# A change to a kernel

A Trainium2 kernel in Tile for eight cores. Each change is traced through the code before it is run; then its result is given, and at the end why.

## The inputs

From the reference program:

~~~python
kernel_name = 'mk_seq_postln_d1_jaxref_r4_20a0b9'
_drawn_inputs = setup_float32
def setup_float32(seed: int=0):
    np.random.seed(seed)
    _w = jnp.asarray
    def _L0_attn_setup():
        import jax, jax.numpy as jnp
        import numpy as np
        HIDDEN = 512
        KEY = 512
        EPS = 1e-05
        key = jax.random.key(0)
        k1, k2, k3 = jax.random.split(key, 3)
        B, S = (4, 512)
        x = jax.random.normal(k1, (B, S, HIDDEN), dtype=jnp.float32)
        bq = 1.0 / np.sqrt(HIDDEN)
        qkv = jax.random.uniform(k2, (HIDDEN, KEY * 3), minval=-bq, maxval=bq, dtype=jnp.float32)
        bo = 1.0 / np.sqrt(KEY)
        o_proj = jax.random.uniform(k3, (KEY, HIDDEN), minval=-bo, maxval=bo, dtype=jnp.float32)
        gamma = jnp.ones((HIDDEN,), dtype=jnp.float32)
        beta = jnp.zeros((HIDDEN,), dtype=jnp.float32)
        return {'x': x, 'qkv': qkv, 'o_proj': o_proj, 'gamma': gamma, 'beta': beta}
    _L0_attn_in = _L0_attn_setup()
    def _L0_ffn_setup():
        import jax, jax.numpy as jnp
        import numpy as np
        TOP_K = 2
        key = jax.random.key(0)
        ks = jax.random.split(key, 5)
        B, S, D, INTER, E = (4, 512, 512, 512, 8)
        x = jax.random.normal(ks[0], (B, S, D), dtype=jnp.float32)
        w1 = jax.random.normal(ks[1], (INTER, D), dtype=jnp.float32) * (1.0 / np.sqrt(D))
        w3 = jax.random.normal(ks[2], (INTER, INTER), dtype=jnp.float32) * (1.0 / np.sqrt(INTER))
        w2 = jax.random.normal(ks[3], (D, INTER), dtype=jnp.float32) * (1.0 / np.sqrt(INTER))
        wr = jax.random.normal(ks[4], (E, D), dtype=jnp.float32) * (1.0 / np.sqrt(D))
        return {'x': x, 'w1': w1, 'w3': w3, 'w2': w2, 'wr': wr}
    _L0_ffn_in = _L0_ffn_setup()
    _d = {'L0_attn_x': _L0_attn_in['x'], 'L0_attn_qkv': _L0_attn_in['qkv'], 'L0_attn_o_proj': _L0_attn_in['o_proj'], 'L0_attn_gamma': _L0_attn_in['gamma'], 'L0_attn_beta': _L0_attn_in['beta'], 'L0_ffn_w1': _L0_ffn_in['w1'], 'L0_ffn_w3': _L0_ffn_in['w3'], 'L0_ffn_w2': _L0_ffn_in['w2'], 'L0_ffn_wr': _L0_ffn_in['wr']}
    _x0 = _d['L0_attn_x']
    _d['L0_attn_x'] = jax.random.normal(jax.random.fold_in(jax.random.key(0), 1), (4, 2048, 512), dtype=_x0.dtype)
    del _x0
    return _d
def setup_float32(seed=0):
    import zlib
    import numpy as np
    out = dict(_drawn_inputs(seed))
    spreads = {'L0_attn_gamma': (1.0, 0.6), 'L0_attn_beta': (0.0, 0.504)}
    factors = {'L0_attn_qkv': 3.067, 'L0_attn_o_proj': 2.912, 'L0_ffn_w1': 8.0, 'L0_ffn_wr': 8.0}
    for name, (base, spread) in spreads.items():
        noise = np.random.default_rng([zlib.crc32(name.encode()), seed]).standard_normal(out[name].shape)
        drawn = base * np.exp(spread * noise) if base else spread * noise
        out[name] = jnp.asarray(drawn.astype(out[name].dtype))
    for name, factor in factors.items():
        out[name] = (out[name] * factor).astype(out[name].dtype)
    return out
def setup_inputs():
    return {k: jnp.asarray(v).astype(jnp.bfloat16) for k, v in setup_float32(0).items()}
~~~

## The kernel

This version passes the check below. Lines that stand in the diff are not repeated here, as marked.

~~~python
# ... lines 1 to 7 stand in the diff
BF16 = mybir.dt.bfloat16
# ... lines 9 to 25 stand in the diff
    nc = tc.nc
    out = outs[0]
    x = ins["L0_attn_x"]
    qkv, wo = ins["L0_attn_qkv"], ins["L0_attn_o_proj"]
    gam, bet = ins["L0_attn_gamma"], ins["L0_attn_beta"]
    w1, w3, w2, wr = (ins["L0_ffn_" + n] for n in ("w1", "w3", "w2", "wr"))
# ... lines 32 to 92 stand in the diff
                for ci in range(2):
# ... lines 94 to 190 stand in the diff
            ss = []
            for c in range(nch):
                lo, hi = c * 512, min(nk, c * 512 + 512)
                s = ps_s.tile([P, 512], F32, name="s")
                last = c == nch - 1
                for b in range(4):
                    nc.tensor.matmul(s[:, 0:hi - lo], lhsT=yT[:, b, j * P:(j + 1) * P], rhs=zT[:, b, lo:hi],
                                     start=b == 0, stop=b == 3 and not last)
                if last:
                    nc.tensor.matmul(s[:, hi - lo - 256:hi - lo], lhsT=ident[:], rhs=mask[:],
# ... lines 201 to 288 stand in the diff
            nc.vector.tensor_tensor(df[:], m8[:, :, 0], m8[:, :, 1], ALU.subtract)
            th = sm.tile([P, 4], F32, name="th")
            nc.scalar.activation(th[:], df[:], ACT.Tanh, scale=0.5)
            gg = sm.tile([P, 4, 2], F32, name="gg")
            nc.vector.tensor_scalar(gg[:, :, 0], th[:], 0.5, 0.5, ALU.mult, ALU.add)
            nc.vector.tensor_scalar(gg[:, :, 1], th[:], -0.5, 0.5, ALU.mult, ALU.add)
            oh = sm.tile([P, 2, 4, 8], F32, name="oh")
            for k in range(2):
# ... lines 297 to 366 stand in the diff
~~~

## The check

Each version is built for the chip and then run in the instruction-level simulator with its race detector on. The run must end, and the outputs must be finite and agree with the reference within bounds. A version can fail by a data race, a semaphore race, a deadlock, NaN or inf, wrong values, a read of memory that it has not written, or a refusal by the build. The simulator fills memory that was never written with NaN and refuses most reads of bytes that still belong to an earlier tile. Tile gives a tile its slot at its first write; tiles of one tag take their slots in the order in which the code first writes them, while other ready work may be reordered; a deadlock over slots is found when the kernel is built.

## Change 1, to the kernel above

~~~diff
--- before.py
+++ after.py
@@ -1,7 +1,7 @@
 import math
+from contextlib import ExitStack
 import numpy as np
 import concourse.bass as bass
-import concourse.tile as tile
 from concourse import masks, mybir
 from concourse.libnrt import get_dma_mask_from_physical, logical_to_physical_core_id
 F32 = mybir.dt.float32
@@ -9,17 +9,25 @@
 ACT = mybir.ActivationFunctionType
 ALU = mybir.AluOpType
 AX = mybir.AxisListType
+ENG = mybir.EngineType
 P = 128
 NS = 8
 EPS = 1e-5
 NEG = -1e30
+CHIP = [list(range(8))]
 def input_shard_spec():
-    return {"L0_attn_x": (("core_a", "core_b"), None, None)}
+    blk = ("hbm", ("core_a", "core_b"))
+    return {
+        "L0_attn_x": (("core_a", "core_b"), None, None),
+        "L0_attn_o_proj": (None, "hbm"),
+        "L0_ffn_w1": blk,
+        "L0_ffn_w3": blk,
+        "L0_ffn_w2": blk,
+    }
 def _mask_table():
     t = np.zeros((2, P, 2 * P), np.float32)
     s = np.arange(P)
-    tri = np.where(s[None, :] <= s[:, None], 0.0, NEG)
-    t[:, :, :P] = tri
+    t[:, :, :P] = np.where(s[None, :] <= s[:, None], 0.0, NEG)
     t[0, :, P:] = NEG
     return t
 def kernel(tc, ins, outs):
@@ -32,61 +40,88 @@
     isq = 1.0 / math.sqrt(512.0)
     table = nc.inline_tensor(_mask_table(), name="mask_table")
     par_sp = nc.sync.partition_id() % 2
-    par_pool = nc.gpsimd.partition_id() % 2
-    from contextlib import ExitStack
+    pid_pool = nc.gpsimd.partition_id()
     with ExitStack() as st:
         const = st.enter_context(tc.sbuf_pool(name="const", bufs=1))
-        wk = st.enter_context(tc.sbuf_pool(name="wk", bufs=3))
+        wk = st.enter_context(tc.sbuf_pool(name="wk", bufs=2))
         sm = st.enter_context(tc.sbuf_pool(name="sm", bufs=4))
+        dr = st.enter_context(tc.tile_pool(name="dr", bufs=1, space=bass.MemoryType.DRAM))
         ps_s = st.enter_context(tc.psum_pool(name="ps_s", bufs=4))
         ps_t = st.enter_context(tc.psum_pool(name="ps_t", bufs=2))
         ps_m = st.enter_context(tc.psum_pool(name="ps_m", bufs=2))
         ident = const.tile([P, P], BF16, name="ident")
         masks.make_identity(nc, ident[:])
+        nhalf = const.tile([P, 4], F32, name="nhalf")
+        nc.gpsimd.memset(nhalf[:], -0.5)
+        wqk = const.tile([P, 4, 1024], BF16, name="wqk")
+        qv = qkv.rearrange("(b p) n -> p b n", p=P)
+        xs = const.tile([P, 16, 512], BF16, name="xs")
+        xr = x[0].rearrange("(j two q) f -> two q j f", two=2, q=P)
+        xd = xs[:].rearrange("p (j two) f -> p two j f", two=2)
+        def xload(w, j0, n):
+            sel = par_sp if w == 0 else 1 - par_sp
+            nc.sync.dma_start(xd[:, w, j0:j0 + n, :],
+                              xr[bass.ds(sel, 1), :, j0:j0 + n, :].rearrange("o q j f -> q (o j) f"))
+        nc.scalar.dma_start(wqk[:, :, 0:512], qv[:, :, 0:512])
+        xload(0, 0, 2)
+        xload(1, 0, 2)
+        nc.scalar.dma_start(wqk[:, :, 512:1024], qv[:, :, 512:1024])
+        g4 = const.tile([P, 4], BF16, name="g4")
+        b4 = const.tile([P, 4], BF16, name="b4")
+        nc.scalar.dma_start(g4[:], gam.rearrange("(b p) -> p b", p=P))
+        nc.scalar.dma_start(b4[:], bet.rearrange("(b p) -> p b", p=P))
+        xload(0, 2, 2)
+        xload(1, 2, 2)
+        wvn = const.tile([P, 512], BF16, name="wvn")
+        nc.gpsimd.dma_start(wvn[:], qkv.rearrange("(b p) n -> b p n", p=P)[bass.ds(pid_pool // 2, 1), :, 1024:1536]
+                            .rearrange("o p n -> p (o n)"))
+        won = const.tile([P, 4, 256], BF16, name="won")
+        nc.scalar.dma_start(won[:], wo.rearrange("(b p) n -> p b n", p=P))
+        wn = const.tile([P, 3, 2, P], BF16, name="wn")
+        for k, w in enumerate((w1, w3, w2)):
+            nc.scalar.dma_start(wn[:, k], w.rearrange("(b p) n -> p b n", p=P))
         mask = const.tile([P, 2 * P], BF16, name="mask")
-        nc.gpsimd.dma_start(mask[:], table[bass.ds(par_pool, 1)].rearrange("o p f -> p (o f)"))
-        nhalf = const.tile([P, NS], F32, name="nhalf")
-        nc.gpsimd.memset(nhalf[:], -0.5)
+        nc.gpsimd.dma_start(mask[:], table[bass.ds(pid_pool % 2, 1)].rearrange("o p f -> p (o f)"))
+        xload(0, 4, 2)
+        xload(1, 4, 2)
+        xload(0, 6, 2)
+        xload(1, 6, 2)
+        wrs = const.tile([8, 512], BF16, name="wrs")
+        nc.scalar.dma_start(wrs[:], wr[:, :])
         iota8 = const.tile([P, 8], F32, name="iota8")
         nc.gpsimd.iota(iota8[:], [[1, 8]], base=0, channel_multiplier=0,
                        allow_small_or_imprecise_dtypes=True)
         frecv = const.tile([P, 8, 32], F32, name="frecv")
         nc.gpsimd.memset(frecv[:], 0.0)
-        wqkv = const.tile([P, 4, 1536], BF16, name="wqkv")
-        qv = qkv.rearrange("(b p) n -> p b n", p=P)
-        nc.scalar.dma_start(wqkv[:, :, 0:512], qv[:, :, 0:512])
-        nc.sync.dma_start(wqkv[:, :, 512:1024], qv[:, :, 512:1024])
-        g4 = const.tile([P, 4], BF16, name="g4")
-        b4 = const.tile([P, 4], BF16, name="b4")
-        nc.scalar.dma_start(g4[:], gam.rearrange("(b p) -> p b", p=P))
-        nc.scalar.dma_start(b4[:], bet.rearrange("(b p) -> p b", p=P))
-        xs = const.tile([P, 16, 512], BF16, name="xs")
-        xr = x[0].rearrange("(j two q) f -> two q j f", two=2, q=P)
-        xd = xs[:].rearrange("p (j two) f -> p two j f", two=2)
-        for h in range(4):
-            js = slice(2 * h, 2 * h + 2)
-            nc.sync.dma_start(xd[:, 0, js, :], xr[bass.ds(par_sp, 1), :, js, :].rearrange("o q j f -> q (o j) f"))
-            nc.sync.dma_start(xd[:, 1, js, :], xr[bass.ds(1 - par_sp, 1), :, js, :].rearrange("o q j f -> q (o j) f"))
-        nc.scalar.dma_start(wqkv[:, :, 1024:1536], qv[:, :, 1024:1536])
-        wos = const.tile([P, 4, 512], BF16, name="wos")
-        nc.scalar.dma_start(wos[:], wo.rearrange("(b p) n -> p b n", p=P))
-        wn = {}
-        for nme, w in (("w1", w1), ("w3", w3), ("w2", w2)):
-            wn[nme] = const.tile([P, 4, 512], BF16, name="n_" + nme)
-            nc.sync.dma_start(wn[nme][:], w.rearrange("(b p) n -> p b n", p=P))
-        wrs = const.tile([8, 512], BF16, name="wrs")
-        nc.sync.dma_start(wrs[:], wr[:, :])
         gf = const.tile([P, 4], F32, name="gf")
-        nc.vector.tensor_copy(gf[:], g4[:])
         gs = const.tile([P, 4], F32, name="gs")
-        nc.vector.tensor_scalar(gs[:], g4[:], isq, None, ALU.mult)
-        evac_i = [0]
-        def evac(o, i):
-            evac_i[0] += 1
-            if evac_i[0] % 2:
-                nc.scalar.copy(o, i)
-            else:
-                nc.vector.tensor_copy(o, i)
+        wqT = const.tile([P, 4, 512], BF16, name="wqT")
+        wkT = const.tile([P, 4, 512], BF16, name="wkT")
+        mm = const.tile([P, 4, 512], BF16, name="mm")
+        dsb = const.tile([P, 4], BF16, name="dsb")
+        csb = const.tile([P, 4], F32, name="csb")
+        zs = const.tile([P, 16, 512], BF16, name="zs")
+        zT = const.tile([P, 4, 2048], BF16, name="zT")
+        yT = const.tile([P, 4, 1024], BF16, name="yT")
+        wsh = const.tile([P, 4, 256], BF16, name="wsh")
+        wall = const.tile([P, 8, 4, 256], BF16, name="wall")
+        wvT = const.tile([P, 4, P], BF16, name="wvT")
+        bbc = const.tile([P, 4, P], BF16, name="bbc")
+        bo = const.tile([P, 512], F32, name="bo")
+        xb = const.tile([P, NS, 512], F32, name="xb")
+        x1 = const.tile([P, NS, 512], BF16, name="x1")
+        x1T = const.tile([P, 4, NS * P], BF16, name="x1T")
+        ot = const.tile([P, NS, 512], BF16, name="ot")
+        wrT = const.tile([P, 4, 8], BF16, name="wrT")
+        gate = const.tile([P, NS, 8], BF16, name="gate")
+        lgs = const.tile([P, NS, 8], F32, name="lgs")
+        h1 = const.tile([P, 4, NS * P], BF16, name="h1")
+        fs = const.tile([P, 32], F32, name="fs")
+        recv = dr.tile([NS, 7, P, 512], BF16, name="recv")
+        def wfull(k, b):
+            return wall[:, 2 * b:2 * b + 2, k, :]
+        def wcols(k, b, c):
+            return wall[:, 2 * b + c // 2, k, (c % 2) * P:(c % 2 + 1) * P]
         def transpose512(dst, src):
             for c2 in range(2):
                 pt = ps_t.tile([P, 2, 4, P], BF16, name="pt")
@@ -94,97 +129,73 @@
                     for b in range(4):
                         c = 2 * c2 + ci
                         nc.tensor.transpose(pt[:, ci, b, :], src[:, b, c * P:(c + 1) * P], ident[:])
-                evac(dst[:, 2 * c2:2 * c2 + 2, :], pt[:].rearrange("p a b q -> p a (b q)"))
-        wqT = const.tile([P, 4, 512], BF16, name="wqT")
-        wkT = const.tile([P, 4, 512], BF16, name="wkT")
-        transpose512(wqT, wqkv[:, :, 0:512])
-        transpose512(wkT, wqkv[:, :, 512:1024])
-        mm = const.tile([P, 4, 512], BF16, name="mm")
-        for i in range(4):
-            pm = ps_m.tile([P, 512], F32, name="pm")
+                nc.scalar.copy(dst[:, 2 * c2:2 * c2 + 2, :], pt[:].rearrange("p a b q -> p a (b q)"))
+        def fold_qk():
+            for i in range(4):
+                pm = ps_m.tile([P, 512], F32, name="pm")
+                for k in range(4):
+                    nc.tensor.matmul(pm[:], lhsT=wqT[:, k, i * P:(i + 1) * P], rhs=wkT[:, k, :],
+                                     start=k == 0, stop=k == 3)
+                nc.scalar.activation(mm[:, i, :], pm[:], ACT.Identity, scale=gs[:, i:i + 1])
+        def fold_c():
+            pd = ps_s.tile([P, 4], F32, name="s")
             for k in range(4):
-                nc.tensor.matmul(pm[:], lhsT=wqT[:, k, i * P:(i + 1) * P], rhs=wkT[:, k, :],
-                                 start=k == 0, stop=k == 3)
-            nc.scalar.activation(mm[:, i, :], pm[:], ACT.Identity, scale=gs[:, i:i + 1])
-        pd = ps_m.tile([P, 4], F32, name="pm")
-        for k in range(4):
-            for i in range(4):
-                nc.tensor.matmul(pd[:, k:k + 1], lhsT=wqkv[:, i, k * P:(k + 1) * P], rhs=b4[:, i:i + 1],
-                                 start=i == 0, stop=i == 3)
-        dsb = const.tile([P, 4], BF16, name="dsb")
-        nc.vector.tensor_scalar(dsb[:], pd[:], isq, None, ALU.mult)
-        pc = ps_m.tile([P, 4], F32, name="pm")
-        for j in range(4):
-            for k in range(4):
-                nc.tensor.matmul(pc[:, j:j + 1], lhsT=wkT[:, k, j * P:(j + 1) * P], rhs=dsb[:, k:k + 1],
-                                 start=k == 0, stop=k == 3)
-        csb = const.tile([P, 4], F32, name="csb")
-        nc.vector.tensor_tensor(csb[:], pc[:], gf[:], ALU.mult)
-        zs = const.tile([P, 16, 512], BF16, name="zs")
-        zT = const.tile([P, 4, 2048], BF16, name="zT")
-        yT = const.tile([P, 4, 1024], BF16, name="yT")
-        def rstd_pow(o, var, n):
-            nc.gpsimd.tensor_scalar(o, var, EPS, None, ALU.add)
-            nc.gpsimd.tensor_tensor(o, o, nhalf[:, 0:n], ALU.pow)
-        def ln1(h):
+                for i in range(4):
+                    nc.tensor.matmul(pd[:, k:k + 1], lhsT=wqk[:, i, k * P:(k + 1) * P], rhs=b4[:, i:i + 1],
+                                     start=i == 0, stop=i == 3)
+            nc.vector.tensor_scalar(dsb[:], pd[:], isq, None, ALU.mult)
+            pc = ps_s.tile([P, 4], F32, name="s")
+            for j in range(4):
+                for k in range(4):
+                    nc.tensor.matmul(pc[:, j:j + 1], lhsT=wkT[:, k, j * P:(j + 1) * P], rhs=dsb[:, k:k + 1],
+                                     start=k == 0, stop=k == 3)
+            nc.vector.tensor_tensor(csb[:], pc[:], gf[:], ALU.mult)
+        def prep_blocks():
+            pt = ps_t.tile([P, 4, P], BF16, name="pt")
+            for v in range(4):
+                nc.tensor.transpose(pt[:, v, :], wvn[:, v * P:(v + 1) * P], ident[:])
+            nc.scalar.copy(wvT[:], pt[:])
+            pt = ps_t.tile([P, 3, 2, P], BF16, name="pt")
+            for k in range(3):
+                for b in range(2):
+                    nc.tensor.transpose(pt[:, k, b, :], wn[:, k, b, :], ident[:])
+            nc.scalar.copy(wsh[:, 1:4, :], pt[:].rearrange("p k b q -> p k (b q)"))
+            pw = ps_m.tile([P, 256], F32, name="pm")
+            for v in range(4):
+                nc.tensor.matmul(pw[:], lhsT=wvT[:, v, :], rhs=won[:, v, :], start=v == 0, stop=v == 3)
+            nc.scalar.copy(wsh[:, 0, :], pw[:])
+        mvs = {}
+        def ln_stats(h):
             mv = sm.tile([P, 4, 2], F32, name="mv")
             rs = sm.tile([P, 4], F32, name="rs")
             for t in range(4):
                 stt = sm.tile([P, 6], F32, name="stt")
                 nc.vector.bn_stats(stt[:], xs[:, 4 * h + t, :])
                 nc.vector.bn_aggr(mv[:, t, :], stt[:])
-            rstd_pow(rs[:], mv[:, :, 1], 4)
+            nc.gpsimd.tensor_scalar(rs[:], mv[:, :, 1], EPS, None, ALU.add)
+            nc.gpsimd.tensor_tensor(rs[:], rs[:], nhalf[:], ALU.pow)
+            mvs[h] = (mv, rs)
+        def ln_z(h):
+            mv, rs = mvs[h]
             for t in range(4):
                 nc.vector.tensor_scalar(zs[:, 4 * h + t, :], xs[:, 4 * h + t, :], mv[:, t, 0:1], rs[:, t:t + 1],
                                         ALU.subtract, ALU.mult)
-            for j in (2 * h, 2 * h + 1):
-                pt = ps_t.tile([P, 4, 2, P], BF16, name="pt")
-                for t in range(2):
-                    for b in range(4):
-                        nc.tensor.transpose(pt[:, b, t, :], zs[:, 2 * j + t, b * P:(b + 1) * P], ident[:])
-                evac(zT[:, :, j * 256:(j + 1) * 256], pt[:].rearrange("p b t q -> p b (t q)"))
+        def z_transpose(j):
+            pt = ps_t.tile([P, 4, 2, P], BF16, name="pt")
+            for t in range(2):
+                for b in range(4):
+                    nc.tensor.transpose(pt[:, b, t, :], zs[:, 2 * j + t, b * P:(b + 1) * P], ident[:])
+            nc.scalar.copy(zT[:, :, j * 256:(j + 1) * 256], pt[:].rearrange("p b t q -> p b (t q)"))
         def yproj(g):
             for jb in range(4):
-                py = ps_m.tile([P, 512], F32, name="pm")
+                py = ps_m.tile([P, 256], F32, name="pm")
                 for i in range(4):
-                    rhs = zT[:, i, g * 1024:(g + 1) * 1024].rearrange("p (j w q) -> p j w q", w=2, q=P)[:, :, 0, :]
+                    rhs = zT[:, i, g * 512:(g + 1) * 512].rearrange("p (j w q) -> p j w q", w=2, q=P)[:, :, 0, :]
                     nc.tensor.matmul(py[:], lhsT=mm[:, i, jb * P:(jb + 1) * P], rhs=rhs, start=i == 0, stop=i == 3)
-                nc.scalar.activation(yT[:, jb, g * 512:(g + 1) * 512], py[:], ACT.Identity,
+                nc.scalar.activation(yT[:, jb, g * 256:(g + 1) * 256], py[:], ACT.Identity,
                                      scale=gf[:, jb:jb + 1], bias=csb[:, jb:jb + 1])
-        ln1(0)
-        ln1(1)
-        yproj(0)
-        ln1(2)
-        ln1(3)
-        yproj(1)
-        wvT = const.tile([P, 4, 512], BF16, name="wvT")
-        transpose512(wvT, wqkv[:, :, 1024:1536])
-        wvo = const.tile([P, 4, 512], BF16, name="wvo")
-        for i in range(4):
-            pm = ps_m.tile([P, 512], F32, name="pm")
-            for k in range(4):
-                nc.tensor.matmul(pm[:], lhsT=wvT[:, k, i * P:(i + 1) * P], rhs=wos[:, k, :],
-                                 start=k == 0, stop=k == 3)
-            nc.scalar.activation(wvo[:, i, :], pm[:], ACT.Identity, scale=gf[:, i:i + 1])
-        pe = ps_m.tile([P, 4], F32, name="pm")
-        for k in range(4):
-            for i in range(4):
-                nc.tensor.matmul(pe[:, k:k + 1], lhsT=wqkv[:, i, 1024 + k * P:1024 + (k + 1) * P],
-                                 rhs=b4[:, i:i + 1], start=i == 0, stop=i == 3)
-        ebc = const.tile([P, 4, P], BF16, name="ebc")
-        nc.vector.tensor_copy(ebc[:], pe[:].unsqueeze(2).to_broadcast([P, 4, P]))
-        pb = ps_m.tile([P, 512], F32, name="pm")
-        for k in range(4):
-            nc.tensor.matmul(pb[:], lhsT=ebc[:, k, :], rhs=wos[:, k, :], start=k == 0, stop=k == 3)
-        bo = const.tile([P, 512], F32, name="bo")
-        nc.vector.tensor_copy(bo[:], pb[:])
-        x1 = const.tile([P, NS, 512], BF16, name="x1")
-        x1T = const.tile([P, 4, NS * P], BF16, name="x1T")
-        ot = const.tile([P, NS, 512], BF16, name="ot")
-        def attention(j):
-            xb = wk.tile([P, 512], F32, name="xb")
-            nc.gpsimd.tensor_scalar(xb[:], xs[:, 2 * j, :], 2.0, None, ALU.mult)
-            nc.gpsimd.tensor_tensor(xb[:], xb[:], bo[:], ALU.add)
+        S = {}
+        def scores(j):
             nk = (2 * j + 2) * P
             nch = (nk + 511) // 512
             mx = sm.tile([P, 4], F32, name="mx")
@@ -201,88 +212,88 @@
                                      start=False, stop=True)
                 nc.vector.reduce_max(mx[:, c:c + 1], s[:, 0:hi - lo], axis=AX.X)
                 ss.append((s, lo, hi))
+            S[j] = dict(ss=ss, mx=mx, nch=nch)
+        def expo(j):
+            d = S[j]
+            nch = d["nch"]
             nm = sm.tile([P, 1], F32, name="nm")
-            nc.vector.tensor_reduce(nm[:], mx[:, 0:nch], axis=AX.X, op=ALU.max, negate=True)
+            nc.vector.tensor_reduce(nm[:], d["mx"][:, 0:nch], axis=AX.X, op=ALU.max, negate=True)
             pr = wk.tile([P, 2048], BF16, name="pr")
             l4 = sm.tile([P, 4], F32, name="l4")
-            for c, (s, lo, hi) in enumerate(ss):
+            for c, (s, lo, hi) in enumerate(d["ss"]):
                 nc.scalar.activation(pr[:, lo:hi], s[:, 0:hi - lo], ACT.Exp, bias=nm[:], scale=1.0,
                                      accum_out=l4[:, c:c + 1])
-            ls = sm.tile([P, 1], F32, name="ls")
-            nc.vector.reduce_sum(ls[:], l4[:, 0:nch], axis=AX.X)
-            ri = sm.tile([P, 1], F32, name="ri")
-            nc.vector.reciprocal(ri[:], ls[:])
+            d.update(pr=pr, l4=l4)
+        def ptrans(j):
+            d = S[j]
             prT = wk.tile([P, 16, P], BF16, name="prT")
             nt = 2 * j + 2
             for t0 in range(0, nt, 8):
                 n = min(8, nt - t0)
                 pt = ps_t.tile([P, 8, P], BF16, name="pt")
                 for t in range(n):
-                    nc.tensor.transpose(pt[:, t, :], pr[:, (t0 + t) * P:(t0 + t + 1) * P], ident[:])
-                evac(prT[:, t0:t0 + n, :], pt[:, 0:n, :])
+                    nc.tensor.transpose(pt[:, t, :], d["pr"][:, (t0 + t) * P:(t0 + t + 1) * P], ident[:])
+                if t0 == 0:
+                    nc.vector.tensor_copy(prT[:, t0:t0 + n, :], pt[:, 0:n, :])
+                else:
+                    nc.scalar.copy(prT[:, t0:t0 + n, :], pt[:, 0:n, :])
+            d["prT"] = prT
+        def av(j):
+            d = S[j]
+            nt = 2 * j + 2
             po = ps_m.tile([P, 4, P], F32, name="pm")
             for b in range(4):
                 for t in range(nt):
-                    nc.tensor.matmul(po[:, b, :], lhsT=zs[:, t, b * P:(b + 1) * P], rhs=prT[:, t, :],
+                    nc.tensor.matmul(po[:, b, :], lhsT=zs[:, t, b * P:(b + 1) * P], rhs=d["prT"][:, t, :],
                                      start=t == 0, stop=t == nt - 1)
+            ls = sm.tile([P, 1], F32, name="ls")
+            nc.vector.reduce_sum(ls[:], d["l4"][:, 0:d["nch"]], axis=AX.X)
+            ri = sm.tile([P, 1], F32, name="ri")
+            nc.vector.reciprocal(ri[:], ls[:])
             oT = wk.tile([P, 4, P], BF16, name="oT")
-            evac(oT[:], po[:])
+            nc.vector.tensor_tensor(oT[:], po[:], gf[:].unsqueeze(2).to_broadcast([P, 4, P]), ALU.mult)
+            d.update(oT=oT, ri=ri)
+        def wvo(j):
+            d = S[j]
             pu = ps_m.tile([P, 512], F32, name="pm")
             for b in range(4):
-                nc.tensor.matmul(pu[:], lhsT=oT[:, b, :], rhs=wvo[:, b, :], start=b == 0, stop=b == 3)
+                nc.tensor.matmul(pu[:], lhsT=d["oT"][:, b, :], rhs=wfull(0, b), start=b == 0, stop=b == 3)
             u = wk.tile([P, 512], F32, name="u")
-            nc.vector.scalar_tensor_tensor(u[:], pu[:], ri[:], xb[:], ALU.mult, ALU.add)
+            nc.vector.scalar_tensor_tensor(u[:], pu[:], d["ri"][:], xb[:, j, :], ALU.mult, ALU.add)
             stt = sm.tile([P, 6], F32, name="stt")
             mv = sm.tile([P, 2], F32, name="mv2")
             nc.vector.bn_stats(stt[:], u[:])
             nc.vector.bn_aggr(mv[:], stt[:])
-            r1 = sm.tile([P, 1], F32, name="r1")
-            r2 = sm.tile([P, 1], F32, name="r2")
-            rstd_pow(r1[:], mv[:, 1:2], 1)
-            nc.gpsimd.tensor_tensor(r2[:], r1[:], r1[:], ALU.mult)
-            nc.gpsimd.tensor_tensor(r2[:], r2[:], mv[:, 1:2], ALU.mult)
-            rstd_pow(r2[:], r2[:], 1)
-            nc.gpsimd.tensor_tensor(r2[:], r2[:], r1[:], ALU.mult)
-            nc.vector.tensor_scalar(x1[:, j, :], u[:], mv[:, 0:1], r1[:], ALU.subtract, ALU.mult)
-            nc.gpsimd.tensor_scalar(ot[:, j, :], u[:], mv[:, 0:1], r2[:], ALU.subtract, ALU.mult)
-        for j in range(NS):
-            attention(j)
-        w1T = const.tile([P, 4, 512], BF16, name="w1T")
-        w3T = const.tile([P, 4, 512], BF16, name="w3T")
-        w2T = const.tile([P, 4, 512], BF16, name="w2T")
-        transpose512(w1T, wn["w1"])
-        transpose512(w3T, wn["w3"])
-        transpose512(w2T, wn["w2"])
-        wrT = const.tile([P, 4, 8], BF16, name="wrT")
-        ptr = ps_t.tile([P, 4, 8], BF16, name="pt")
-        for b in range(4):
-            nc.tensor.transpose(ptr[:, b, :], wrs[:, b * P:(b + 1) * P], ident[0:8, 0:8])
-        nc.vector.tensor_copy(wrT[:], ptr[:])
-        gate = const.tile([P, NS, 8], BF16, name="gate")
-        h1 = const.tile([P, 4, NS * P], BF16, name="h1")
-        fs = const.tile([P, 32], F32, name="fs")
-        facc = ps_s.tile([P, 4, 8], F32, name="s")
-        for g in range(2):
-            for j2 in range(2):
-                pt = ps_t.tile([P, 4, 2, P], BF16, name="pt")
-                j = 4 * g + 2 * j2
-                for t in range(2):
-                    for b in range(4):
-                        nc.tensor.transpose(pt[:, b, t, :], x1[:, j + t, b * P:(b + 1) * P], ident[:])
-                evac(x1T[:, :, j * P:(j + 2) * P], pt[:].rearrange("p b t q -> p b (t q)"))
-            pl = ps_m.tile([P, 4, 8], F32, name="pm")
-            for t in range(4):
-                j = 4 * g + t
-                for b in range(4):
-                    nc.tensor.matmul(pl[:, t, :], lhsT=x1T[:, b, j * P:(j + 1) * P], rhs=wrT[:, b, :],
-                                     start=b == 0, stop=b == 3)
-            lg = sm.tile([P, 4, 8], F32, name="lg")
-            nc.vector.tensor_copy(lg[:], pl[:])
+            rr = sm.tile([P, 2], F32, name="rr")
+            nc.gpsimd.tensor_scalar(rr[:, 0:1], mv[:, 1:2], EPS, None, ALU.add)
+            nc.gpsimd.tensor_scalar(rr[:, 1:2], mv[:, 1:2], 1.0 + EPS, EPS * EPS, ALU.mult, ALU.add)
+            nc.gpsimd.tensor_tensor(rr[:], rr[:], nhalf[:, 0:2], ALU.pow)
+            d.update(u=u, mv=mv, rr=rr)
+        def norm(j):
+            d = S[j]
+            mv, rr, u = d["mv"], d["rr"], d["u"]
+            nc.vector.tensor_scalar(x1[:, j, :], u[:], mv[:, 0:1], rr[:, 0:1], ALU.subtract, ALU.mult)
+            nb = sm.tile([P, 1], F32, name="nb")
+            nc.vector.tensor_scalar(nb[:], mv[:, 0:1], rr[:, 1:2], -1.0, ALU.mult, ALU.mult)
+            nc.scalar.activation(ot[:, j, :], u[:], ACT.Identity, scale=rr[:, 1:2], bias=nb[:])
+        def x1_transpose(j):
+            pt = ps_t.tile([P, 4, P], BF16, name="pt")
+            for b in range(4):
+                nc.tensor.transpose(pt[:, b, :], x1[:, j, b * P:(b + 1) * P], ident[:])
+            nc.vector.tensor_copy(x1T[:, :, j * P:(j + 1) * P], pt[:])
+        def logits(j):
+            pl = ps_m.tile([P, 8], F32, name="pm")
+            for b in range(4):
+                nc.tensor.matmul(pl[:], lhsT=x1T[:, b, j * P:(j + 1) * P], rhs=wrT[:, b, :],
+                                 start=b == 0, stop=b == 3)
+            nc.vector.tensor_copy(lgs[:, j, :], pl[:])
+        def gates(g):
+            js = slice(4 * g, 4 * g + 4)
             m8 = sm.tile([P, 4, 8], F32, name="m8")
             i8 = sm.tile([P, 4, 8], mybir.dt.uint32, name="i8")
             for t in range(4):
-                nc.vector.max(m8[:, t, :], lg[:, t, :])
-                nc.vector.max_index(i8[:, t, :], m8[:, t, :], lg[:, t, :])
+                nc.vector.max(m8[:, t, :], lgs[:, 4 * g + t, :])
+                nc.vector.max_index(i8[:, t, :], m8[:, t, :], lgs[:, 4 * g + t, :])
             idf = sm.tile([P, 4, 2], F32, name="idf")
             nc.vector.tensor_copy(idf[:], i8[:, :, 0:2])
             df = sm.tile([P, 4], F32, name="df")
@@ -297,70 +308,163 @@
                 nc.vector.tensor_tensor(oh[:, k], iota8[:].unsqueeze(1).to_broadcast([P, 4, 8]),
                                         idf[:, :, k:k + 1].to_broadcast([P, 4, 8]), ALU.is_equal)
                 nc.vector.tensor_tensor(oh[:, k], oh[:, k], gg[:, :, k:k + 1].to_broadcast([P, 4, 8]), ALU.mult)
-            nc.vector.tensor_tensor(gate[:, 4 * g:4 * g + 4, :], oh[:, 0], oh[:, 1], ALU.add)
+            nc.vector.tensor_tensor(gate[:, js, :], oh[:, 0], oh[:, 1], ALU.add)
+        def ffn1(g):
             for ib in range(4):
-                ph = ps_m.tile([P, 512], F32, name="pm")
+                ph = ps_s.tile([P, 512], F32, name="s")
                 for b in range(4):
-                    nc.tensor.matmul(ph[:], lhsT=w1T[:, b, ib * P:(ib + 1) * P],
-                                     rhs=x1T[:, b, g * 512:(g + 1) * 512], start=b == 0, stop=b == 3)
+                    nc.tensor.matmul(ph[:], lhsT=wcols(1, b, ib), rhs=x1T[:, b, g * 512:(g + 1) * 512],
+                                     start=b == 0, stop=b == 3)
                 nc.scalar.activation(h1[:, ib, g * 512:(g + 1) * 512], ph[:], ACT.Silu)
-            for t in range(4):
-                j = 4 * g + t
-                ph = ps_m.tile([P, 512], F32, name="pm")
-                for b in range(4):
-                    nc.tensor.matmul(ph[:], lhsT=h1[:, b, j * P:(j + 1) * P], rhs=w3T[:, b, :],
-                                     start=b == 0, stop=b == 3)
-                h2 = wk.tile([P, 512], BF16, name="h2")
-                nc.scalar.activation(h2[:], ph[:], ACT.Silu)
-                for b in range(4):
-                    nc.tensor.matmul(facc[:, b, :], lhsT=h2[:, b * P:(b + 1) * P], rhs=gate[:, j, :],
-                                     start=j == 0 and b == 0, stop=j == NS - 1 and b == 3, skip_group_check=True)
-        nc.vector.tensor_copy(fs[:], facc[:].rearrange("p b e -> p (b e)"))
-        dr = st.enter_context(tc.tile_pool(name="dr", bufs=1, space=bass.MemoryType.DRAM))
-        recv = dr.tile([7, P, NS, 512], BF16, name="recv")
-        outr = out.rearrange("b (j two q) f -> b two q j f", two=2, q=P)
-        with tc.collective(replica_groups=[list(range(8))], shared_outs=[recv[:], frecv[:]], sems=2) as cc:
-            s_out, s_f = cc.sems
-            for arm in tc.SwitchCoreId([mybir.EngineType.Pool], n=128):
+        def ffn2(j):
+            ph = ps_s.tile([P, 512], F32, name="s")
+            for b in range(4):
+                nc.tensor.matmul(ph[:], lhsT=h1[:, b, j * P:(j + 1) * P], rhs=wfull(2, b),
+                                 start=b == 0, stop=b == 3)
+            h2 = wk.tile([P, 512], BF16, name="h2")
+            nc.scalar.activation(h2[:], ph[:], ACT.Silu)
+            S[j]["h2"] = h2
+        facc = []
+        def facc_add(j):
+            if not facc:
+                facc.append(ps_m.tile([P, 4, 8], F32, name="pm"))
+            for b in range(4):
+                nc.tensor.matmul(facc[0][:, b, :], lhsT=S[j]["h2"][:, b * P:(b + 1) * P], rhs=gate[:, j, :],
+                                 start=j == 0 and b == 0, stop=j == NS - 1 and b == 3, skip_group_check=True)
+        outr = out.rearrange("b (j two q) f -> b two j q f", two=2, q=P)
+        def send(cc, arm, dst_ap, src_ap, sem):
+            dst = logical_to_physical_core_id(arm.logical - arm.logical % 8)
+            cc.remote_dma(dst_ap, src_ap, remote_sem=sem, pid=dst % 8, routing_id=arm.pa.rid,
+                          dma_engine_mask=get_dma_mask_from_physical(arm.pa.phys, dst))
+        def arrivals(arm):
+            return sum(get_dma_mask_from_physical(logical_to_physical_core_id(arm.logical + r),
+                                                  arm.pa.phys).bit_count() for r in range(1, 8))
+        def gather(cc, j):
+            for arm in tc.SwitchCoreId([ENG.Pool], n=128):
                 me = arm.logical % 8
-                base = arm.logical - me
                 if me:
-                    dst = logical_to_physical_core_id(base)
-                    m = get_dma_mask_from_physical(arm.pa.phys, dst)
-                    pnc, rid = dst % 8, arm.pa.rid
-                    cc.remote_dma(recv[me - 1], ot[:], remote_sem=s_out, pid=pnc, routing_id=rid,
-                                  dma_engine_mask=m)
-                    cc.remote_dma(frecv[:, me, :], fs[:], remote_sem=s_f, pid=pnc, routing_id=rid,
-                                  dma_engine_mask=m)
-                else:
+                    if j < NS:
+                        send(cc, arm, recv[j, me - 1], ot[:, j, :], cc.sems[j])
+                    else:
+                        send(cc, arm, frecv[:, me, :], fs[:], cc.sems[NS])
+                    continue
+                if j == 0:
                     cc.wait_entry_barrier(synchronizes=[recv[:], frecv[:]])
-                    nc.gpsimd.dma_start(outr[0, 0, 8:P], ot[8:P])
-                    nc.gpsimd.dma_start(outr[0, 0, 0:8, 1:NS], ot[0:8, 1:NS])
-                    n = 0
-                    for r in range(1, 8):
-                        src = logical_to_physical_core_id(base + r)
-                        n += get_dma_mask_from_physical(src, arm.pa.phys).bit_count()
-                    cc.wait_inc(s_out, n, acquire=[recv[:]])
-                    cc.wait_inc(s_f, n, acquire=[frecv[:]])
-                    for r in range(1, 8):
-                        nc.gpsimd.dma_start(outr[r // 2, r % 2], recv[r - 1])
-        nc.vector.tensor_copy(frecv[:, 0, :], fs[:])
-        fsum = const.tile([P, 32], BF16, name="fsum")
-        fsf = const.tile([P, 32], F32, name="fsf")
-        nc.vector.tensor_reduce(fsf[:], frecv[:].rearrange("p r c -> p c r"), axis=AX.X, op=ALU.add)
-        nc.vector.tensor_copy(fsum[:], fsf[:])
-        pf = ps_m.tile([8, 512], F32, name="pm")
-        for b in range(4):
-            nc.tensor.matmul(pf[:], lhsT=fsum[:, b * 8:(b + 1) * 8], rhs=w2T[:, b, :], start=b == 0, stop=b == 3)
-        fin = const.tile([8, 512], F32, name="fin")
-        nc.vector.tensor_tensor(fin[:], pf[:], x1[0:8, 0, :], ALU.add)
-        st8 = const.tile([8, 6], F32, name="st8")
-        mv8 = const.tile([8, 2], F32, name="mv8")
-        r8 = const.tile([8, 1], F32, name="r8")
-        nc.vector.bn_stats(st8[:], fin[:])
-        nc.vector.bn_aggr(mv8[:], st8[:])
-        nc.gpsimd.tensor_scalar(r8[:], mv8[:, 1:2], EPS, None, ALU.add)
-        nc.gpsimd.tensor_tensor(r8[:], r8[:], nhalf[0:8, 0:1], ALU.pow)
-        fo = const.tile([8, 512], BF16, name="fo")
-        nc.vector.tensor_scalar(fo[:], fin[:], mv8[:, 0:1], r8[:], ALU.subtract, ALU.mult)
-        nc.sync.dma_start(out[0, 0:8, :], fo[:])
+                    nc.gpsimd.dma_start(outr[0, 0, 0, 8:P], ot[8:P, 0, :])
+                elif j < NS:
+                    nc.gpsimd.dma_start(outr[0, 0, j], ot[:, j, :])
+                if j > 0:
+                    cc.wait_inc(cc.sems[j - 1], arrivals(arm), acquire=[recv[j - 1]])
+                    nc.gpsimd.dma_start(outr[0, 1, j - 1], recv[j - 1, 0])
+                    nc.gpsimd.dma_start(outr[1:4, :, j - 1], recv[j - 1, 1:7].rearrange("(b t) q f -> b t q f", t=2))
+                if j == NS:
+                    cc.wait_inc(cc.sems[NS], arrivals(arm), acquire=[frecv[:]])
+        ordered = {ENG.PE, ENG.Activation, ENG.DVE}
+        with tc.manual_schedule(engines=ordered):
+            nc.scalar.activation(gs[:, 0:1], nhalf[:, 0:1], ACT.Exp)
+            ln_stats(0)
+            nc.vector.tensor_copy(gf[:], g4[:])
+            nc.vector.tensor_scalar(gs[:], g4[:], isq, None, ALU.mult)
+            transpose512(wqT, wqk[:, :, 0:512])
+            transpose512(wkT, wqk[:, :, 512:1024])
+            fold_qk()
+            ln_z(0)
+            ln_stats(1)
+            fold_c()
+            prep_blocks()
+            with tc.collective(replica_groups=CHIP, shared_outs=[wall[:]], sems=1) as cc:
+                inc = cc.remote_dma_broadcast_einops(
+                    wall[:].rearrange("p r k c -> p r (k c)"), wsh[:].rearrange("p k c -> p (k c)"),
+                    remote_sem=cc.sems[0], repeat="R p f -> S p R f")
+                cc.wait_inc(cc.sems[0], inc, acquire=[wall[:]])
+            z_transpose(0)
+            z_transpose(1)
+            yproj(0)
+            ln_z(1)
+            scores(0)
+            z_transpose(2)
+            z_transpose(3)
+            yproj(1)
+            expo(0)
+            ptr = ps_m.tile([P, 4, 8], BF16, name="pm")
+            for b in range(4):
+                nc.tensor.transpose(ptr[:, b, :], wrs[:, b * P:(b + 1) * P], ident[0:8, 0:8])
+            nc.vector.tensor_copy(wrT[:], ptr[:])
+            nc.vector.tensor_copy(bbc[:], b4[:].unsqueeze(2).to_broadcast([P, 4, P]))
+            with tc.collective(replica_groups=CHIP, shared_outs=[recv[:], frecv[:]], sems=NS + 1) as cc:
+                for j in range(1, NS + 3):
+                    if j < NS:
+                        scores(j)
+                    if 0 <= j - 1 < NS:
+                        ptrans(j - 1)
+                    if j < NS:
+                        expo(j)
+                    if j == 1:
+                        ln_stats(2)
+                        ln_z(2)
+                        z_transpose(4)
+                        z_transpose(5)
+                        yproj(2)
+                    if j == 2:
+                        ln_stats(3)
+                        ln_z(3)
+                        z_transpose(6)
+                        z_transpose(7)
+                        yproj(3)
+                        pb = ps_m.tile([P, 512], F32, name="pm")
+                        for b in range(4):
+                            nc.tensor.matmul(pb[:], lhsT=bbc[:, b, :], rhs=wfull(0, b), start=b == 0, stop=b == 3)
+                        nc.vector.tensor_copy(bo[:], pb[:])
+                        for s in range(NS):
+                            nc.gpsimd.tensor_scalar(xb[:, s, :], xs[:, 2 * s, :], 2.0, None, ALU.mult)
+                            nc.gpsimd.tensor_tensor(xb[:, s, :], xb[:, s, :], bo[:], ALU.add)
+                    if 0 <= j - 2 < NS:
+                        wvo(j - 2)
+                    if 0 <= j - 3 < NS:
+                        x1_transpose(j - 3)
+                        logits(j - 3)
+                    if 0 <= j - 1 < NS:
+                        av(j - 1)
+                    if j == NS:
+                        ffn1(0)
+                        gates(0)
+                    if j == NS + 1:
+                        for t in range(4):
+                            ffn2(t)
+                    if 0 <= j - 2 < NS:
+                        norm(j - 2)
+                    if 0 <= j - 3 < NS:
+                        gather(cc, j - 3)
+                x1_transpose(NS - 1)
+                logits(NS - 1)
+                for t in range(4):
+                    facc_add(t)
+                gates(1)
+                ffn1(1)
+                for t in range(4, NS):
+                    ffn2(t)
+                    if t > 4:
+                        facc_add(t - 1)
+                facc_add(NS - 1)
+                nc.vector.tensor_copy(fs[:], facc[0][:].rearrange("p b e -> p (b e)"))
+                gather(cc, NS)
+            nc.vector.tensor_copy(frecv[:, 0, :], fs[:])
+            fsf = const.tile([P, 32], F32, name="fsf")
+            fsum = const.tile([P, 32], BF16, name="fsum")
+            nc.vector.tensor_reduce(fsf[:], frecv[:].rearrange("p r c -> p c r"), axis=AX.X, op=ALU.add)
+            nc.vector.tensor_copy(fsum[:], fsf[:])
+            pf = ps_s.tile([8, 512], F32, name="s")
+            for b in range(4):
+                nc.tensor.matmul(pf[:], lhsT=fsum[:, b * 8:(b + 1) * 8], rhs=wfull(3, b), start=b == 0, stop=b == 3)
+            fin = const.tile([8, 512], F32, name="fin")
+            nc.vector.tensor_tensor(fin[:], pf[:], x1[0:8, 0, :], ALU.add)
+            st8 = const.tile([8, 6], F32, name="st8")
+            mv8 = const.tile([8, 2], F32, name="mv8")
+            r8 = const.tile([8, 1], F32, name="r8")
+            nc.vector.bn_stats(st8[:], fin[:])
+            nc.vector.bn_aggr(mv8[:], st8[:])
+            nc.gpsimd.tensor_scalar(r8[:], mv8[:, 1:2], EPS, None, ALU.add)
+            nc.gpsimd.tensor_tensor(r8[:], r8[:], nhalf[0:8, 0:1], ALU.pow)
+            fo = const.tile([8, 512], BF16, name="fo")
+            nc.vector.tensor_scalar(fo[:], fin[:], mv8[:, 0:1], r8[:], ALU.subtract, ALU.mult)
+            nc.sync.dma_start(out[0, 0:8, :], fo[:])
~~~

### Trace

1. Diff in order.
 - Imports, `ENG`, `CHIP`; the shard spec now splits `o_proj` columns by hbm and w1/w3/w2 in blocks; the mask table only loses a name.
 - Pools: `wk` bufs 3 to 2, `dr` moves up, `nhalf` shrinks to [P,4].
 - Loads: `wqk`, `wvn`, `won`, `wn` shards, `xload`; const tiles `wall`, `wsh`, `xb`, `lgs`; `recv` becomes [8,7,P,512].
 - Phases become functions: folds, LN, scores, expo, ptrans, av, wvo, norm, logits, gates, ffn1/2, facc_add. Tags are s(4), pt(2), pm(2).
 - `gather` uses one semaphore per row tile plus one for `fs`.
 - The body runs under `manual_schedule` for PE, Activation and DVE, with two collectives.

2. Shards. x is split by core_a, core_b into 4 batches, so hbm is parity `pid % 2`, in line with `par_sp`. `won` is [512,256] as "(b p) n" with b=4: fits [P,4,256]. A w block is 256 x 128: fits `wn[:, k]` [P,2,P]. The transpose gives W^T rows of block ab, columns half hbm. For r = 2·ab + hbm, `wall[:, 2 * b:2 * b + 2, k, :]` is W^T row block b with all 512 columns; `wcols` with c=3 takes rank 2b+1, columns 128:256. Correct.

3. Folded weights. `wvn` takes row block `pid_pool // 2` and columns 1024:1536; `pw` is that block times half of wo: slot k=0. Gamma formerly scaled `wvo` rows; now `oT` is po times `gf` on the same feature axis. The bias `pb` uses bbc (beta) against unscaled wall: beta·Wv·Wo, as before.

4. Second LN. Old: r1·(v·r1² + EPS)^-0.5. New `rr[:,1]`: (v(1+EPS)+EPS²)^-0.5, the same algebraically. `nb` is -mean·rr; Identity gives (u-mean)·rr. Operands are SBUF [P,1], legal for ScalarE. No Pool instruction touches PSUM.

5. Are z and y written before scores? scores(0): z_transpose(0), yproj(0), zT 0:256. scores(1): 512 columns, blocks 0 and 1. scores(2): 768, needs z_transpose(2) and yproj(1), both before the loop. scores(4): 1280, z_transpose(4) and yproj(2) at j=1. scores(7): 2048 columns, z_transpose(7) and yproj(3) at j=2. `rhs` for yproj is [P,2,P], 256 columns, matching py. Every reader finds its bytes.

6. Does tag s deadlock? scores(7) takes four slots; expo(7) frees them in the same trip, before ffn1(0) at j=8. scores(8) does not exist. pd and pc are read by DVE at once. Tag pt: each tile is evacuated immediately. Tag pm: po, pu, pl are each read soon after; `facc` takes one slot after the loop and nothing else of pm follows, since ffn uses s and `pf` uses s. No cycle.

7. wk tags with two slots. pr(j) is written at j and read by ptrans at j+1, before expo(j+1). prT lives inside one trip; oT goes from trip j+1 to j+2; u stays within one trip. h2 differs: at j=9 ffn2(0..3) writes four tiles, and the readers `facc_add(t)` come only after the loop. Is that a deadlock?

8. ACT stops at h2(2), waiting for facc_add(0) on PE. PE order from there: ffn2(2), ffn2(3) matmuls (s slots free), x1_transpose(7) at j=10, logits(7), both again after the loop, then facc_add(0). The transpose needs x1(7), written by DVE in norm(7); its evacuation and the logits copy are DVE too. norm(7) on ACT, ot(7), sits behind h2(3), but only gather(7) on Pool reads it. facc_add(0) needs h2(0) and gate 0..3, from gates(0) at j=8. So PE reaches facc_add(0) without ACT; h2(0) frees, h2(2) proceeds; facc_add(1) frees h2(1) for h2(3). facc_add(2) waits for h2(2), now possible. h2(4) needs facc_add(2), earlier in PE order; h2(5) needs facc_add(3). Per-engine order has no cycle. Whether the builder keeps engines apart across the Pool-only switch of gather(6) and gather(7) is not printed; if those blocks held all engines, h2(2) would be stuck. The switch names `[ENG.Pool]` alone.

9. Repeated x1_transpose(7) and logits(7) rewrite identical values; tracked dependences order them.

10. LN on Pool: `nhalf[:]` [P,4] matches rs; `nhalf[:, 0:2]` matches rr. xb at j=2 comes before wvo(0) in the same trip, after bo, which reads wall after its acquire.

11. PSUM bits. pd, pc: groups run one after another, so a later start clearing bits harms nothing finished. facc: one start at j=0,b=0; the Trainium skill's PSUM page says a matmul without first_mm overwrites where the bit is clear, so b=1..3 at j=0 overwrite and later j add. No foreign matmul enters that bank meanwhile.

12. Gather. Senders write `recv[j, me-1]` on `cc.sems[j]`; the root at gather(j) waits sems[j-1] for arrivals of seven senders, each semaphore used by one tile, then copies. j=1 waits sems[0]; j=8 waits sems[7] and sems[8]. recv[j,1:7] as (3,2) lands on out batches 1..3, both parities; recv[j,0] on outr[0,1]. Root j=0 leaves rows 0:8 for the final write. The entry barrier comes at j=0, before any wait. frecv's memset precedes the collective that shares it, and column 0 is written after the acquire. Senders never wait on root progress past entry.

13. Wall broadcast: no earlier access to wall, one semaphore, `acquire=[wall[:]]` before readers. wsh slots 0 and 1:4 are both written by prep_blocks.

14. Space: the large const tiles total about 140 KiB, smaller ones about 12, wk about 24; below 208 by a wide margin. PSUM is 4+2+2 banks.

15. The riskiest access is h2 with four tiles in two slots; it closes because PE reaches `facc_add(0)` with nothing from ACT behind it. The forecast is a pass, with a build deadlock there as the main alternative.

Verdict before the run: it passes the check (chance of passing: 69 in 100).

### Result

The version passed the check.

## Why change 1 passed

A near version failed with a data race:

~~~text
concourse.bass_interp.WorkerRaceCondition: Worker process crashed during simulation: 1 (exit code 1)
Worker 1 raised bass_rust.RaceCondition: Multi-core race on recv_181: prior op issued by core 3, current op issued by core 3 (detected on core 0)
WRITE(recv_181) without proper synchronization with prior op WRITE(recv_181) that updates collective_8_88 to 16, but this WRITE only waited on collective_8_88 >= 0.
[cut]
~~~

From that version to this one:

~~~diff
--- before.py
+++ after.py
@@ -442,5 +442,4 @@
                 gates(1)
                 ffn1(1)
-                gather(cc, NS - 1)
                 for t in range(4, NS):
                     ffn2(t)
~~~

It holds because every receive slice is sent to once. `for j in range(1, NS + 3)` runs j = 1 to 10, so `gather(cc, j - 3)` runs for 0 to 7, and `gather(cc, NS)` follows for `fs`. Each sender therefore makes one `send(cc, arm, recv[j, me - 1], ot[:, j, :], cc.sems[j])` per tile, each tile into its own slice with its own semaphore.

This is where it could easily have broken: the tail after the loop already repeats `x1_transpose(NS - 1)` and `logits(NS - 1)` from trip 10. The near version repeats the last gather as well, with `gather(cc, NS - 1)` after `ffn1(1)`. The local repeats are ordered; the second send is not.

Its message reports two WRITEs of `recv_181`, both issued by core 3 and detected on core 0. The pair is the two sends of `ot[:, 7, :]`, into `recv[7, 2]` if core 3 is `me` 3: the code writes only tile 7's slices of `recv` twice. The prior one takes a collective semaphore to 16, while the later "only waited on collective_8_88 >= 0", so nothing orders it after the first. The rule comes from the message: a second remote write to the same bytes, made by a second call of `send`, must be ordered after the first one's count. The differing line is the only source of the second write.

On a chip. No chip run of this version is shown, and a pass in the simulator leaves that open.

The trace in hindsight. The forecast was right. Step 12 treats the part that the near version breaks, but its "each semaphore used by one tile" holds in the near version too: there tile 7 uses `cc.sems[7]` twice. It listed the waits but did not count the calls of `gather`. Step 9 noticed the repeated local calls for tile 7 without asking whether a send was repeated too.

Step 15 is false in "with nothing from ACT behind it": `facc_add(0)` reads h2(0), a Silu on ScalarE, as step 8 itself says. The true fact is that it needs no ScalarE work from h2(2) onward.

Step 14's "smaller ones about 12" is too low: the printed small const tiles come to about 17 KiB per partition. The total still lies well below 208 KiB.

Step 8's doubt whether `gather(6)` and `gather(7)` hold all engines rested on unprinted builder behaviour; the pass settles it, along with the slot order of h2 and pm.

To carry over. When a loop with sends is given a tail that repeats the last trip's calls, list the index of every remote send over loop and tail: each receive slice needs one send, or a second one that waits at least for the first one's count.
